# A change to a kernel

A Trainium2 kernel in Tile for eight cores. Each change is traced through the code before it is run; then its result is given, and at the end why.

## The inputs

From the reference program:

~~~python
kernel_name = 'mk_macaron_d2_jaxref_r8_098385'
~~~

The reference program's inputs, by name, type and shape, before any split over the cores:

~~~text
L0_attn_Z_in: bfloat16 [4, 256, 256]
L0_attn_A_l: bfloat16 [32, 32]
L0_attn_r_l: bfloat16 [1]
L0_attn_B_l: bfloat16 [32, 32]
L0_attn_C_l: bfloat16 [32, 32]
L0_ffn_rn_pre1: bfloat16 [256]
L0_ffn_rn_pre2: bfloat16 [256]
L0_ffn_rn_post1: bfloat16 [256]
L0_ffn_rn_post2: bfloat16 [256]
L0_ffn_rn_post: bfloat16 [256]
L0_ffn_w_gate: bfloat16 [256, 1024]
L0_ffn_w_up: bfloat16 [256, 1024]
L0_ffn_w_down: bfloat16 [1024, 256]
L0_ffn_router_w: bfloat16 [256, 8]
L0_ffn_router_scale: bfloat16 [256]
L0_ffn_per_expert_scale: bfloat16 [8]
L0_ffn_we_gate: bfloat16 [8, 256, 128]
L0_ffn_we_up: bfloat16 [8, 256, 128]
L0_ffn_we_down: bfloat16 [8, 128, 256]
L1_attn_w_dkv: bfloat16 [128, 256]
L1_attn_w_q: bfloat16 [256, 256]
L1_attn_w_uk: bfloat16 [256, 128]
L1_attn_w_uv: bfloat16 [256, 128]
L1_attn_w_o: bfloat16 [256, 256]
L1_ffn_wg: bfloat16 [256, 8]
L1_ffn_w1: bfloat16 [8, 128, 256]
L1_ffn_w2: bfloat16 [8, 256, 128]
~~~

## The kernel

This version passes the check below.

~~~python
import numpy as np
from concourse import mybir
import concourse.bass as bass
from concourse.masks import make_identity
from concourse.libnrt import (
    PhysicalAddress,
    get_dma_mask_from_physical,
    logical_to_physical_core_id,
)
BF = mybir.dt.bfloat16
FH = mybir.dt.float16
F32 = mybir.dt.float32
ALU = mybir.AluOpType
ACT = mybir.ActivationFunctionType
AX = mybir.AxisListType
POOL = mybir.EngineType.Pool
ENG = {mybir.EngineType.PE, mybir.EngineType.Activation, mybir.EngineType.DVE, mybir.EngineType.Pool}
NEG = -30000.0
RT = (1.0 + 1e-6) ** -0.5
def input_shard_spec():
    return {"L0_attn_Z_in": (("core_a", "core_b"), "hbm", None)}
def _route(arm, target):
    phys = logical_to_physical_core_id(target, arm.node_id_4)
    pa = PhysicalAddress.from_phys(phys, node_id=arm.node_id_4)
    mask = get_dma_mask_from_physical(arm.pa.phys, pa.phys)
    return dict(pid=pa.pnc, routing_id=pa.rid, dma_engine_mask=mask), bin(mask).count("1")
def _count(arm, source, target):
    a, b = (logical_to_physical_core_id(k, arm.node_id_4) for k in (source, target))
    return bin(get_dma_mask_from_physical(a, b)).count("1")
def kernel(tc, ins, outs):
    nc = tc.nc
    V, S, G, PE = nc.vector, nc.scalar, nc.gpsimd, nc.tensor
    out = outs[0]
    groups = [list(range(8))]
    pcol = np.zeros((8, 128, 4), np.float32)
    for k in range(8):
        half = k % 2
        pcol[k, :, 0] = 1.0
        if half == 0:
            pcol[k, :32, 0] = 0.0
        pcol[k, :, 1] = 1.0 - half
        pcol[k, :, 2] = half
    pcol_d = nc.inline_tensor(pcol, name="pcol_d")
    eps_row = np.zeros((2, 129), np.float16)
    eps_row[:, 0:128] = 1.0
    eps_row[0, 128] = 0.016
    eps_row[1, 128] = 0.016 - np.float64(eps_row[0, 128])
    eps_d = nc.inline_tensor(eps_row, name="eps_d")
    qi, ki = np.meshgrid(np.arange(128), np.arange(128), indexing="ij")
    own = np.where(ki <= qi, ki / 16.0, NEG)
    own_d = nc.inline_tensor(np.stack([own, own.T], 1).astype(np.float16), name="own_d")
    crow = np.zeros((8, 640), np.float16)
    crow[:, 17:128:32] = 1.0
    crow[0::2, 128:] = NEG
    crow[1::2, 128:] = np.tile((np.arange(128) - 128) / 16.0, 4)
    crow_d = nc.inline_tensor(crow, name="crow_d")
    with (
        tc.sbuf_pool(name="w", bufs=1) as W,
        tc.sbuf_pool(name="a", bufs=2) as A,
        tc.sbuf_pool(name="st", bufs=2) as ST,
        tc.psum_pool(name="ps", bufs=1) as PS,
        tc.manual_schedule(engines=ENG),
    ):
        turn = [0]
        def ps(shape, dtype=F32, bank=None):
            if bank is None:
                bank = turn[0] % 8
                turn[0] += 1
            return PS.tile(shape, dtype, tag=f"ps{bank}", name="ps")
        xb = W.tile([128, 256], BF, name="xb")
        wg = W.tile([128, 2, 1024], BF, name="wg")
        wu = W.tile([128, 2, 1024], BF, name="wu")
        eg = W.tile([128, 8, 2, 128], BF, name="eg")
        eu = W.tile([128, 8, 2, 128], BF, name="eu")
        wd = W.tile([128, 8, 256], BF, name="wd")
        ed = W.tile([128, 8, 256], BF, name="ed")
        ident = W.tile([128, 128], FH, name="ident")
        rn0 = W.tile([128, 2], BF, name="rn0")
        rnr = W.tile([1, 2, 256], BF, name="rnr")
        ones = W.tile([1, 128], BF, name="ones")
        rwb = W.tile([128, 2, 8], BF, name="rwb")
        pesr = W.tile([1, 8], BF, name="pesr")
        post = W.tile([128, 3, 256], BF, name="post")
        pc = W.tile([128, 4], F32, name="pc")
        abc = W.tile([32, 3, 32], BF, name="abc")
        rl = W.tile([128, 1], BF, name="rl")
        w1n = W.tile([128, 8, 256], BF, name="w1n")
        w2n = W.tile([128, 8, 2, 128], BF, name="w2n")
        wgr = W.tile([128, 2, 8], BF, name="wgr")
        wqn = W.tile([128, 2, 256], BF, name="wqn")
        won = W.tile([128, 2, 256], BF, name="won")
        wdkvn = W.tile([128, 256], BF, name="wdkvn")
        wukn = W.tile([128, 2, 128], BF, name="wukn")
        wuvn = W.tile([128, 2, 128], BF, name="wuvn")
        bias = W.tile([128, 2, 128], FH, name="bias")
        crow_t = W.tile([1, 640], FH, name="crow_t")
        epsr = W.tile([2, 129], FH, name="epsr")
        dma = nc.sync.dma_start
        dma(out=xb[:], in_=ins["L0_attn_Z_in"].rearrange("a s d -> (a s) d"))
        dma(out=wg[:], in_=ins["L0_ffn_w_gate"].rearrange("(p j) n -> p j n", j=2))
        dma(out=rn0[:], in_=ins["L0_ffn_rn_pre1"].rearrange("(p j) -> p j", j=2))
        for i, k in ((0, "rn_pre2"), (1, "router_scale")):
            dma(out=rnr[:, i, :], in_=ins["L0_ffn_" + k].rearrange("(a n) -> a n", a=1))
        dma(out=wu[:], in_=ins["L0_ffn_w_up"].rearrange("(p j) n -> p j n", j=2))
        dma(out=rwb[:], in_=ins["L0_ffn_router_w"].rearrange("(p j) e -> p j e", j=2))
        dma(out=pesr[:], in_=ins["L0_ffn_per_expert_scale"].rearrange("(a n) -> a n", a=1))
        dma(out=eg[:], in_=ins["L0_ffn_we_gate"].rearrange("e (p j) m -> p e j m", j=2))
        dma(out=eu[:], in_=ins["L0_ffn_we_up"].rearrange("e (p j) m -> p e j m", j=2))
        dma(out=epsr[:], in_=eps_d[:])
        for a in (0, 4):
            dma(out=wd[:, a:a + 4], in_=ins["L0_ffn_w_down"].rearrange("(c p) n -> p c n", p=128)[:, a:a + 4])
        for a, b in ((0, 4), (4, 6), (6, 8)):
            dma(out=ed[:, a:b], in_=ins["L0_ffn_we_down"][a:b].rearrange("e m h -> m e h"))
        for i, k in enumerate(("rn_post1", "rn_post2", "rn_post")):
            dma(out=post[:, i, :], in_=ins["L0_ffn_" + k][:].partition_broadcast(128))
        dma(out=w1n[:], in_=ins["L1_ffn_w1"].rearrange("e h d -> h e d"))
        pid = nc.sync.partition_id()
        dma(out=pc[:], in_=pcol_d[bass.ds(pid, 1), :, :].rearrange("o p c -> (o p) c"))
        dma(out=w2n[:], in_=ins["L1_ffn_w2"].rearrange("e (p j) h -> p e j h", j=2))
        dma(out=wqn[:], in_=ins["L1_attn_w_q"].rearrange("(c p) d -> p c d", p=128))
        dma(out=won[:], in_=ins["L1_attn_w_o"].rearrange("(c p) d -> p c d", p=128))
        dma(out=wdkvn[:], in_=ins["L1_attn_w_dkv"][:, :])
        dma(out=wukn[:], in_=ins["L1_attn_w_uk"].rearrange("(c p) k -> p c k", p=128))
        dma(out=wuvn[:], in_=ins["L1_attn_w_uv"].rearrange("(c p) k -> p c k", p=128))
        dma(out=wgr[:], in_=ins["L1_ffn_wg"].rearrange("(c p) e -> p c e", p=128))
        dma(out=bias[:], in_=own_d[:])
        dma(out=crow_t[:], in_=crow_d[bass.ds(pid, 1), :])
        fz = W.tile([128, 512], BF, name="fz")
        V.memset(fz[:], 0.0)
        V.memset(ones[:], 1.0)
        cen = W.tile([128, 2, 257], BF, name="cen")
        cpow = W.tile([128, 2], F32, name="cpow")
        G.memset(cpow[:], -0.5)
        make_identity(nc, ident[:])
        G.memset(cen[:, :, 0:256], -1.0 / 256)
        G.memset(cen[:, :, 256:257], 1.0 / 256)
        o = W.tile([128, 257], F32, name="o")
        G.memset(o[:, 256:257], 0.016)
        er = W.tile([1, 640], BF, name="er")
        G.memset(er[:], 0.0)
        G.memset(er[:, 127:128], 1.0)
        G.memset(er[:, 639:640], -1e30)
        gt = W.tile([64, 64], FH, name="gt")
        G.memset(gt[:], 0.0)
        negm = W.tile([128, 2, 4, 64], FH, name="negm")
        kb = W.tile([128, 2], F32, name="kb")
        sel = W.tile([128, 128], FH, name="sel")
        va = W.tile([128, 2, 16, 17], FH, name="va")
        zs = W.tile([64, 256], FH, name="zs")
        ckr = W.tile([128, 128], FH, name="ckr")
        every = W.tile([128, 8, 256], BF, name="every")
        dummy = W.tile([128, 2], F32, name="dummy")
        S.activation(out=dummy[:, 0:1], in_=fz[:, 0:1], func=ACT.Gelu_apprx_tanh)
        def fill(n, cols=512, bank=None):
            if n:
                p = ps([128, 512], bank=bank)
                for _ in range(n):
                    PE.matmul(p[:, 0:cols], lhsT=fz[:, 0:128], rhs=fz[:, 0:cols], start=True, stop=True)
        fill(8)
        identb = W.tile([128, 128], BF, name="identb")
        V.tensor_copy(out=identb[:], in_=ident[:])
        for i in range(2):
            V.tensor_reduce(out=kb[:, i:i + 1], in_=ident[:, 16 + i:128:32], axis=AX.X, op=ALU.add)
        V.tensor_copy(out=sel[:], in_=kb[:, 0:1].to_broadcast([128, 128]))
        for c in range(2):
            V.tensor_scalar(out=cen[:, c, c * 128:(c + 1) * 128], in0=ident[:], scalar1=-1.0 / 256, scalar2=None,
                            op0=ALU.add)
        rnf = W.tile([128, 3, 2], F32, name="rnf")
        rwf = W.tile([128, 2, 8], F32, name="rwf")
        rwh = W.tile([128, 2, 2, 8], FH, name="rwh")
        pesh = W.tile([128, 8], F32, name="pesh")
        posth = W.tile([128, 256], F32, name="posth")
        def rsq(i, eps, name, e=G):
            o = ST.tile([128, 1], F32, name=name)
            u = ST.tile([128, 1], F32, name="u")
            e.tensor_scalar(out=u[:], in0=i, scalar1=eps, scalar2=None, op0=ALU.add)
            G.tensor_tensor(out=o[:], in0=u[:], in1=cpow[:, 0:1], op=ALU.pow)
            return o
        def copy(e, out, in_):
            if e is S:
                S.copy(out=out, in_=in_)
            else:
                V.tensor_copy(out=out, in_=in_)
        def stats(x):
            s6 = ST.tile([128, 6], F32, name="s6")
            V.bn_stats(out=s6[:], in_=x)
            mv = ST.tile([128, 2], F32, name="mv")
            V.bn_aggr(out=mv[:], in_=s6[:])
            return mv
        def normed(x, eps):
            mv = stats(x)
            rs = rsq(mv[:, 1:2], eps, "rs", V)
            z = A.tile([128, 256], FH, name="z")
            V.tensor_scalar(out=z[:], in0=x, scalar1=mv[:, 0:1], scalar2=rs[:], op0=ALU.subtract, op1=ALU.mult)
            return z
        def ffn0(x, first, hook1=lambda: None, hook2=lambda: None):
            mv = stats(x)
            rs = rsq(mv[:, 1:2], 1e-11 / (1.0 + 1e-6), "rs", V)
            y = A.tile([128, 256], FH, name="y")
            yv = y[:].rearrange("t (p j) -> t j p", j=2)
            if first:
                V.tensor_scalar(out=y[:], in0=x, scalar1=mv[:, 0:1], scalar2=rs[:], op0=ALU.subtract, op1=ALU.mult)
                V.tensor_scalar(out=rnf[:, 0], in0=rn0[:], scalar1=RT, scalar2=None, op0=ALU.mult)
                yp = ps([128, 2, 128], FH)
                for j in range(2):
                    PE.transpose(yp[:, j, :], yv[:, j, :], ident[:])
            else:
                V.tensor_scalar(out=y[:], in0=x, scalar1=mv[:, 0:1], scalar2=None, op0=ALU.subtract)
                drs = A.tile([128, 128], FH, name="drs")
                V.tensor_scalar(out=drs[:], in0=ident[:], scalar1=rs[:], scalar2=None, op0=ALU.mult)
                yp2 = [ps([128, 128]) for _ in range(2)]
                for j in range(2):
                    PE.matmul(yp2[j][:], lhsT=yv[:, j, :], rhs=drs[:], start=True, stop=True)
                fill(1)
            y1 = A.tile([128, 2, 128], FH, name="y1")
            y2 = A.tile([128, 2, 128], FH, name="y2")
            yr = A.tile([128, 2, 128], FH, name="yr")
            if first:
                for j in range(2):
                    V.tensor_scalar(out=y1[:, j, :], in0=yp[:, j, :], scalar1=rnf[:, 0, j:j + 1], scalar2=None, op0=ALU.mult)
                S.copy(out=yr[:], in_=yp[:])
                rnp = ps([128, 2, 2], bank=7)
                for k in range(2):
                    for j in range(2):
                        PE.matmul(rnp[:, k, j:j + 1], lhsT=rnr[:, k, j::2], rhs=ones[:, 0:1], start=True, stop=True)
                V.tensor_scalar(out=rnf[:, 1:3], in0=rnp[:], scalar1=RT, scalar2=None, op0=ALU.mult)
                for j in range(2):
                    V.tensor_scalar(out=y2[:, j, :], in0=yp[:, j, :], scalar1=rnf[:, 1, j:j + 1], scalar2=None, op0=ALU.mult)
            else:
                V.tensor_scalar(out=y1[:, 0, :], in0=yp2[0][:], scalar1=rnf[:, 0, 0:1], scalar2=None, op0=ALU.mult)
                S.activation(out=y1[:, 1, :], in_=yp2[1][:], func=ACT.Copy, scale=rnf[:, 0, 1:2])
                for j in range(2):
                    S.copy(out=yr[:, j, :], in_=yp2[j][:])
                    V.tensor_scalar(out=y2[:, j, :], in0=yp2[j][:], scalar1=rnf[:, 1, j:j + 1], scalar2=None, op0=ALU.mult)
            if first:
                for j in range(2):
                    V.tensor_scalar(out=rwf[:, j, :], in0=rwb[:, j, :], scalar1=rnf[:, 2, j:j + 1], scalar2=0.0625,
                                    op0=ALU.mult, op1=ALU.mult)
                V.tensor_copy(out=rwh[:, 0], in_=rwf[:])
                V.tensor_tensor(out=rwh[:, 1], in0=rwf[:], in1=rwh[:, 0], op=ALU.subtract)
            def half(b, w, y):
                p = ps([128, 4, 128])
                for i in range(4):
                    for j in range(2):
                        PE.matmul(p[:, i, :], lhsT=w(4 * b + i, j), rhs=y[:, j, :], start=(j == 0), stop=(j == 1))
                return p
            def gelu(p, name="g"):
                g = A.tile([128, 4, 128], FH, name=name)
                S.activation(out=g[:], in_=p[:], func=ACT.Gelu_apprx_tanh)
                return g
            h = A.tile([128, 8, 128], FH, name="h")
            hm = A.tile([128, 8, 128], FH, name="hm")
            affb = A.tile([128, 4, 128], FH, name="affb")
            dg, du = (lambda n, j: wg[:, j, n * 128:(n + 1) * 128]), (lambda n, j: wu[:, j, n * 128:(n + 1) * 128])
            mg, mu = (lambda n, j: eg[:, n, j, :]), (lambda n, j: eu[:, n, j, :])
            lgp = ps([128, 16])
            lg = lgp[:, 0:8]
            def router():
                for i, (j, hl) in enumerate(((0, 0), (0, 1), (1, 0), (1, 1))):
                    PE.matmul(lg, lhsT=yr[:, j, :], rhs=rwh[:, hl, j, :], start=(i == 0), stop=(i == 3))
            if first:
                pg0, pg1, pu0 = half(0, dg, y1), half(1, dg, y1), half(0, du, y1)
                PE.matmul(lgp[:, 8:16], lhsT=ones[:], rhs=pesr[:], start=True, stop=True)
                router()
                pu1 = half(1, du, y1)
                g0, g1 = gelu(pg0), gelu(pg1)
                V.tensor_scalar(out=pesh[:], in0=lgp[:, 8:16], scalar1=0.5, scalar2=None, op0=ALU.mult)
            else:
                pg0, pu0 = half(0, dg, y1), half(0, du, y1)
                router()
                pg1, pu1 = half(1, dg, y1), half(1, du, y1)
                g0 = gelu(pg0)
            top = ST.tile([128, 8], F32, name="top")
            V.max(out=top[:], in_=lg)
            hb = ST.tile([128, 1], F32, name="hb")
            V.tensor_scalar(out=hb[:], in0=top[:, 0:1], scalar1=top[:, 1:2], scalar2=-0.5, op0=ALU.add, op1=ALU.mult)
            th = ST.tile([128, 8], F32, name="th")
            mk = ST.tile([128, 8], F32, name="mk")
            aff = ST.tile([128, 8], FH, name="aff")
            def chosen():
                V.scalar_tensor_tensor(out=mk[:], in0=lg, scalar=top[:, 1:2], in1=pesh[:], op0=ALU.is_ge, op1=ALU.mult)
            if first:
                chosen()
            S.activation(out=th[:], in_=lg, func=ACT.Tanh, bias=hb[:], scale=1.0)
            def weights():
                V.scalar_tensor_tensor(out=aff[:], in0=th[:], scalar=1.0, in1=mk[:], op0=ALU.add, op1=ALU.mult)
            if first:
                V.tensor_tensor(out=h[:, 0:4, :], in0=pu0[:], in1=g0[:], op=ALU.mult)
                weights()
            else:
                V.tensor_tensor(out=h[:, 0:4, :], in0=pu0[:], in1=g0[:], op=ALU.mult)
                chosen()
                weights()
                g1 = gelu(pg1)
            V.tensor_tensor(out=h[:, 4:8, :], in0=pu1[:], in1=g1[:], op=ALU.mult)
            xc = A.tile([128, 256], F32, name="xc0")
            G.tensor_scalar(out=xc[:], in0=x, scalar1=mv[:, 0:1], scalar2=None, op0=ALU.subtract)
            ve = ST.tile([128, 1], F32, name="ve")
            G.tensor_scalar(out=ve[:], in0=mv[:, 1:2], scalar1=1e-5, scalar2=None, op0=ALU.add)
            if first:
                for i, k in enumerate(("A_l", "B_l", "C_l")):
                    G.dma_start(out=abc[:, i, :], in_=ins["L0_attn_" + k][:, :])
                G.dma_start(out=rl[:], in_=ins["L0_attn_r_l"][:].partition_broadcast(128))
                G.memset(wqt[:], 0.0)
                G.memset(wukt[:], 0.0)
                G.memset(va[:, :, :, 16:17], 1.0)
                G.memset(negm[:], 0.0)
            def spread(b):
                pa = ps([128, 4, 128])
                for i in range(4):
                    PE.matmul(pa[:, i, :], lhsT=aff[:, 4 * b + i:4 * b + i + 1].to_broadcast([128, 128]), rhs=ident[:],
                              start=True, stop=True)
                return pa
            def gated(g, w):
                ga = A.tile([128, 4, 128], FH, name="ga")
                V.tensor_tensor(out=ga[:], in0=g[:], in1=w[:], op=ALU.mult)
                return ga
            pgs = half(0, mg, y2)
            gs0 = gelu(pgs, "gs")
            if first:
                pgs = half(1, mg, y2)
                pa0 = spread(0)
                gs1 = gelu(pgs, "gs")
                pa1 = spread(1)
                S.copy(out=affb[:], in_=pa1[:])
            else:
                pa0 = spread(0)
                pa1 = spread(1)
                S.copy(out=affb[:], in_=pa1[:])
                gs1 = gelu(half(1, mg, y2), "gs")
                S.activation(out=dummy[:, 1:2], in_=fz[:, 0:1], func=ACT.Exp)
            ga = [gated(gs0, pa0)]
            if first:
                ga.append(gated(gs1, affb))
            for b in range(2):
                pu = half(b, mu, y2)
                if b and not first:
                    ga.append(gated(gs1, affb))
                V.tensor_tensor(out=hm[:, 4 * b:4 * b + 4, :], in0=pu[:], in1=ga[b][:], op=ALU.mult)
            junk = A.tile([128, 257], F32, name="junk")
            junkv = A.tile([128, 256], F32, name="junkv")
            def square(p, n):
                s = ST.tile([128, 1], F32, name="ss" + n)
                S.activation(out=junk[:, 0:p.shape[1]], in_=p, func=ACT.Square, scale=0.0625,
                             accum_out=s[:])
                return s
            pd = ps([128, 257])
            PE.matmul(pd[:, 256:257], lhsT=epsr[:, 0:128], rhs=epsr[:, 128:129], start=True, stop=True)
            for i in range(8):
                PE.matmul(pd[:, 0:256], lhsT=h[:, i, :], rhs=wd[:, i, :], start=(i == 0), stop=(i == 7))
            sd = square(pd[:], "d")
            rd = ST.tile([128, 1], F32, name="rrd")
            G.tensor_tensor(out=rd[:], in0=sd[:], in1=cpow[:, 0:1], op=ALU.pow)
            t1 = A.tile([128, 256], F32, name="t1")
            V.scalar_tensor_tensor(out=t1[:], in0=pd[:, 0:256], scalar=rd[:], in1=post[:, 0, :], op0=ALU.mult, op1=ALU.mult)
            pm = ps([128, 257])
            PE.matmul(pm[:, 256:257], lhsT=epsr[:, 0:128], rhs=epsr[:, 128:129], start=True, stop=True)
            for i in range(8):
                PE.matmul(pm[:, 0:256], lhsT=hm[:, i, :], rhs=ed[:, i, :], start=(i == 0), stop=(i == 7))
            sm = square(pm[:], "m")
            if first:
                S.activation(out=posth[:], in_=post[:, 2, :], func=ACT.Copy, scale=0.5)
                fill(6, bank=3)
            rm = ST.tile([128, 1], F32, name="rm")
            G.tensor_tensor(out=rm[:], in0=sm[:], in1=cpow[:, 0:1], op=ALU.pow)
            t2 = A.tile([128, 256], F32, name="t2")
            hook1()
            V.tensor_tensor(out=t2[:], in0=pm[:, 0:256], in1=post[:, 1, :], op=ALU.mult)
            V.scalar_tensor_tensor(out=o[:, 0:256], in0=t2[:], scalar=rm[:], in1=t1[:], op0=ALU.mult, op1=ALU.add)
            so = square(o[:], "o")
            ro = ST.tile([128, 1], F32, name="ro")
            G.tensor_tensor(out=ro[:], in0=so[:], in1=cpow[:, 0:1], op=ALU.pow)
            op = A.tile([128, 256], F32, name="op")
            sop = ST.tile([128, 1], F32, name="sop")
            V.scalar_tensor_tensor(out=op[:], in0=o[:, 0:256], scalar=1.0, in1=posth[:], op0=ALU.mult, op1=ALU.mult,
                                   accum_out=sop[:])
            sq = square(op[:], "q")
            nmo = ST.tile([128, 1], F32, name="nmo")
            V.tensor_scalar(out=nmo[:], in0=sop[:], scalar1=-1.0 / 256, scalar2=None, op0=ALU.mult)
            xo = A.tile([128, 256], F32, name="xo")
            def whole():
                V.scalar_tensor_tensor(out=xo[:], in0=op[:], scalar=ro[:], in1=x, op0=ALU.mult, op1=ALU.add)
            cov = ST.tile([128, 1], F32, name="cov")
            nvo = ST.tile([128, 1], F32, name="nvo")
            def spreads():
                V.scalar_tensor_tensor(out=junkv[:], in0=xc[:], scalar=2.0 / 256, in1=op[:], op0=ALU.mult, op1=ALU.mult,
                                       accum_out=cov[:])
            def spreads2():
                V.scalar_tensor_tensor(out=nvo[:], in0=nmo[:], scalar=nmo[:], in1=sq[:], op0=ALU.mult, op1=ALU.subtract)
            def rscale():
                w = ST.tile([128, 1], F32, name="w")
                V.scalar_tensor_tensor(out=w[:], in0=nvo[:], scalar=ro[:], in1=cov[:], op0=ALU.mult, op1=ALU.subtract)
                v = ST.tile([128, 1], F32, name="v")
                V.scalar_tensor_tensor(out=v[:], in0=w[:], scalar=ro[:], in1=ve[:], op0=ALU.mult, op1=ALU.subtract,
                                       reverse1=True)
                vp = ST.tile([128, 1], F32, name="vp")
                V.tensor_scalar(out=vp[:], in0=v[:], scalar1=1e-5, scalar2=None, op0=ALU.max)
                rs = ST.tile([128, 1], F32, name="rs")
                G.tensor_tensor(out=rs[:], in0=vp[:], in1=cpow[:, 0:1], op=ALU.pow)
                return rs
            if first:
                spreads()
                spreads2()
                rs = rscale()
                whole()
                mo = ST.tile([128, 1], F32, name="mo")
                V.scalar_tensor_tensor(out=mo[:], in0=nmo[:], scalar=ro[:], in1=mv[:, 0:1], op0=ALU.mult, op1=ALU.subtract,
                                       reverse1=True)
                z = A.tile([128, 256], FH, name="z")
                V.tensor_scalar(out=z[:], in0=xo[:], scalar1=mo[:], scalar2=rs[:], op0=ALU.subtract, op1=ALU.mult)
                return xo, z
            opc = A.tile([128, 256], FH, name="opc")
            V.tensor_scalar(out=opc[:], in0=op[:], scalar1=nmo[:], scalar2=None, op0=ALU.add)
            dro = A.tile([128, 128], FH, name="dro")
            V.tensor_scalar(out=dro[:], in0=ident[:], scalar1=ro[:], scalar2=None, op0=ALU.mult)
            spreads()
            def late_scale():
                spreads2()
                return rscale()
            return xo, (y, opc, dro), whole, late_scale
        w1t = W.tile([128, 2, 8, 128], BF, name="w1t")
        w2t = W.tile([128, 8, 2, 128], BF, name="w2t")
        wqt = W.tile([128, 2, 4, 128], BF, name="wqt")
        wot = W.tile([128, 2, 257], FH, name="wot")
        wdkvt = W.tile([128, 2, 128], BF, name="wdkvt")
        wukt = W.tile([128, 4, 128], BF, name="wukt")
        wuvt = W.tile([128, 256], BF, name="wuvt")
        def tw1(c):
            p = ps([128, 8, 128], BF)
            for e in range(8):
                PE.transpose(p[:, e, :], w1n[:, e, c * 128:(c + 1) * 128], identb[:])
            return lambda e: copy(e, w1t[:, c], p[:])
        def tw2(b):
            p = ps([128, 4, 2, 128], BF)
            for e in range(4):
                for j in range(2):
                    PE.transpose(p[:, e, j, :], w2n[:, 4 * b + e, j, :], identb[:])
            return lambda e: copy(e, w2t[:, 4 * b:4 * b + 4], p[:])
        def twq():
            p = ps([128, 2, 2, 128], BF)
            for c in range(2):
                for oc in range(2):
                    PE.transpose(p[:, c, oc, :], wqn[:, oc, c * 128:(c + 1) * 128], identb[:])
            def evac():
                for c in range(2):
                    S.activation(out=wqt[:, c].rearrange("d g (i r) -> d (g i) r", r=32)[:, :, 0:16],
                                 in_=p[:, c].rearrange("d o (h r) -> d (o h) r", r=16), func=ACT.Copy, scale=0.25)
            return evac
        def two():
            pp = [ps([128, 257]) for _ in range(2)]
            for c in range(2):
                for oc in range(2):
                    PE.matmul(pp[c][:], lhsT=won[:, oc, c * 128:(c + 1) * 128], rhs=cen[:, oc, :],
                              start=(oc == 0), stop=(oc == 1))
            def evac(e):
                for c in range(2):
                    copy(e, wot[:, c], pp[c][:])
            return evac
        def tkv():
            p = ps([128, 6, 128], BF)
            for c in range(2):
                PE.transpose(p[:, c, :], wdkvn[:, c * 128:(c + 1) * 128], identb[:])
                PE.transpose(p[:, 2 + c, :], wukn[:, c, :], identb[:])
                PE.transpose(p[:, 4 + c, :], wuvn[:, c, :], identb[:])
            def evac(e):
                copy(e, wdkvt[:], p[:, 0:2, :])
                copy(e, wukt[:].rearrange("d g (i r) -> d (g i) r", r=32)[:, :, 0:16],
                     p[:, 2:4, :].rearrange("d o (h r) -> d (o h) r", r=16))
                copy(e, wuvt[:], p[:, 4:6, :].rearrange("d o q -> d (o q)"))
            return evac
        ccx = tc.collective(replica_groups=groups, shared_outs=[zs[32:64, :]], sems=1, stream="x")
        cx = ccx.__enter__()
        mt = W.tile([128, 128], FH, name="mt")
        rd_ = W.tile([128, 1], F32, name="rdm")
        late = []
        def consts():
            gtp = ps([64, 32])
            for i in range(2):
                PE.matmul(gtp[32 * i:32 * i + 32], lhsT=abc[:, 2, :], rhs=abc[:, 1, :], start=True, stop=True)
            atp = ps([32, 32], BF)
            PE.transpose(atp[:], abc[:, 0, :], identb[0:32, 0:32])
            late.extend((gtp, atp, tw1(0), tw1(1), tw2(0), tw2(1)))
        x1, z = ffn0(xb[:], True, consts)
        gtp, atp, e10, e11, e20, e21 = late
        e10(S)
        S.activation(out=rd_[:], in_=rl[:], func=ACT.Copy, scale=pc[:, 0:1])
        S.activation(out=gt[0:32, 0:32], in_=gtp[0:32, :], func=ACT.Copy, scale=pc[0:32, 1:2])
        S.activation(out=mt[:], in_=ident[:], func=ACT.Copy, scale=rd_[:])
        S.activation(out=gt[32:64, 32:64], in_=gtp[32:64, :], func=ACT.Copy, scale=pc[32:64, 2:3])
        V.scalar_tensor_tensor(out=mt[0:32, 0:32], in0=atp[:], scalar=pc[0:32, 1:2], in1=mt[0:32, 0:32],
                               op0=ALU.mult, op1=ALU.add)
        V.tensor_copy(out=zs[0:32, :], in_=z[0:32, :])
        xz = A.tile([128, 256], F32, name="xz")
        n = 0
        for arm in tc.SwitchCoreId([POOL], n=128):
            to, n = _route(arm, arm.logical ^ 1)
            cx.remote_dma(zs[32:64, :], z[0:32, :], remote_sem=cx.sems[0], **to)
        cx.wait_inc(cx.sems[0], n, acquire=[zs[32:64, :]])
        ccx.__exit__(None, None, None)
        cck = tc.collective(replica_groups=groups, shared_outs=[ckr[:]], sems=1, stream="kv")
        ck_ = cck.__enter__()
        e11(S)
        G.tensor_tensor(out=xz[:], in0=x1[:], in1=z[:], op=ALU.add)
        sp = [ps([128, 256]) for _ in range(2)]
        PE.matmul(sp[1][:], lhsT=er[:, 0:128], rhs=er[:, 384:640], start=True, stop=False)
        fill(1)
        zmp = ps([128, 2, 128])
        for c in range(2):
            PE.matmul(zmp[:, c, :], lhsT=z[:, c * 128:(c + 1) * 128], rhs=mt[:], start=True, stop=True)
        zm = A.tile([128, 2, 128], FH, name="zm")
        S.copy(out=zm[:], in_=zmp[:])
        gxp = ps([64, 256])
        PE.matmul(gxp[:], lhsT=gt[:], rhs=zs[:], start=True, stop=True)
        gx = A.tile([64, 256], FH, name="gx")
        V.tensor_copy(out=gx[:], in_=gxp[:])
        eq = twq()
        PE.matmul(sp[0][:], lhsT=zs[:, 0:128], rhs=gx[:], start=True, stop=True)
        PE.matmul(sp[1][:], lhsT=zs[:, 128:256], rhs=gx[:], start=False, stop=True)
        att = A.tile([128, 2, 256], FH, name="att")
        e20(S)
        S.activation(out=att[:, 0, :], in_=sp[0][:], func=ACT.Relu)
        e21(V)
        V.tensor_scalar(out=att[:, 1, :], in0=sp[1][:], scalar1=0.0, scalar2=None, op0=ALU.max)
        fill(1)
        yp = ps([128, 256])
        for c in range(2):
            PE.matmul(yp[:], lhsT=zm[:, c, :], rhs=att[:, c, :], start=(c == 0), stop=(c == 1))
        x2 = A.tile([128, 256], F32, name="x2")
        V.tensor_tensor(out=x2[:], in0=yp[:], in1=xz[:], op=ALU.add)
        eo = two()
        ek = tkv()
        fill(3)
        eq()
        eo(S)
        ek(S)
        x3, (y, opc, dro), whole, rscale = ffn0(x2[:], False)
        xp = [ps([128, 128], bank=b) for b in (3, 7)]
        for c in range(2):
            PE.matmul(xp[c][:], lhsT=y[:, c * 128:(c + 1) * 128], rhs=ident[:], start=True, stop=False)
        fill(8, bank=6)
        for c in range(2):
            PE.matmul(xp[c][:], lhsT=opc[:, c * 128:(c + 1) * 128], rhs=dro[:], start=False, stop=True)
        xt = A.tile([128, 2, 128], FH, name="xt")
        for c in range(2):
            copy((V, S)[c], xt[:, c, :], xp[c][:])
        def cleared(nums):
            banks = [ps([128, 2, 128], bank=b) for b in nums]
            for p in banks:
                PE.matmul(p[:].rearrange("h e t -> h (e t)"), lhsT=fz[:, 0:128], rhs=fz[:, 0:256], start=True, stop=False)
            return banks
        def ffn1(x, xt, xo, rscale, extra, banks, free):
            lg = ps([128, 8], bank=free[0])
            for c in range(2):
                PE.matmul(lg[:], lhsT=xt[:, c, :], rhs=wgr[:, c, :], start=(c == 0), stop=(c == 1))
            top = ST.tile([128, 8], F32, name="top")
            V.max(out=top[:], in_=lg[:])
            mb = ST.tile([128, 8], BF, name="mb")
            V.tensor_scalar(out=mb[:], in0=lg[:], scalar1=top[:, 3:4], scalar2=-1e30, op0=ALU.is_lt, op1=ALU.mult)
            rs = rscale()
            rh = ST.tile([128, 1], F32, name="rh")
            G.tensor_scalar(out=rh[:], in0=rs[:], scalar1=0.5, scalar2=None, op0=ALU.mult)
            h = A.tile([128, 8, 128], FH, name="h")
            where = [(banks[e // 2], e % 2) for e in range(8)]
            def up(es):
                for e in es:
                    p, i = where[e]
                    for c in range(2):
                        PE.matmul(p[:, i, :], lhsT=w1t[:, c, e, :], rhs=xt[:, c, :], start=False, stop=False)
            def drop(es):
                for e in es:
                    p, i = where[e]
                    PE.matmul(p[:, i, :], lhsT=mb[:, e:e + 1].to_broadcast([128, 128]), rhs=identb[:],
                              start=False, stop=(i == p.shape[1] - 1))
            up(range(5))
            drop(range(4))
            up(range(5, 8))
            drop(range(4, 8))
            S.activation(out=h[:, 0:2, :], in_=banks[0][:], func=ACT.Relu)
            S.activation(out=h[:, 2:4, :], in_=banks[1][:], func=ACT.Relu)
            V.tensor_scalar(out=h[:, 4:6, :], in0=banks[2][:], scalar1=0.0, scalar2=None, op0=ALU.max)
            S.activation(out=h[:, 6:8, :], in_=banks[3][:], func=ACT.Relu)
            extra()
            po = ps([128, 2, 128], bank=free[1])
            for e in range(8):
                PE.matmul(po[:].rearrange("t j p -> t (j p)"), lhsT=h[:, e, :], rhs=w2t[:, e].rearrange("h j p -> h (j p)"),
                          start=(e == 0), stop=(e == 7))
            V.scalar_tensor_tensor(out=xo.rearrange("t (p j) -> t j p", j=2), in0=po[:], scalar=rh[:],
                                   in1=x.rearrange("t (p j) -> t j p", j=2), op0=ALU.mult, op1=ALU.add)
        x4 = A.tile([128, 256], F32, name="x4")
        ffn1(x3[:], xt, x4[:], rscale, whole, cleared((0, 1, 2, 5)), (6, 4))
        def masked(v, bank):
            p = ps([128, 4, 128], bank=bank)
            PE.matmul(p[:], lhsT=ident[:], rhs=bias[:, v, :].unsqueeze(1).to_broadcast([128, 4, 128]),
                      start=True, stop=False)
            return p
        p0 = [masked(0, i) for i in range(4)]
        fill(4, bank=6)
        mv = stats(x4[:])
        rs = rsq(mv[:, 1:2], 1e-5, "rs", V)
        z = A.tile([128, 256], FH, name="z")
        V.tensor_scalar(out=z[:], in0=x4[:], scalar1=mv[:, 0:1], scalar2=None, op0=ALU.subtract)
        drs = A.tile([128, 128], FH, name="drs")
        V.tensor_scalar(out=drs[:], in0=ident[:], scalar1=rs[:], scalar2=None, op0=ALU.mult)
        zt = A.tile([128, 2, 128], FH, name="xt")
        for c in range(2):
            xp = ps([128, 128], bank=6 + c)
            PE.matmul(xp[:], lhsT=z[:, c * 128:(c + 1) * 128], rhs=drs[:], start=True, stop=True)
            copy((V, S)[c], zt[:, c, :], xp[:])
        ckp = ps([128, 128], bank=5)
        for c in range(2):
            PE.matmul(ckp[:], lhsT=wdkvt[:, c, :], rhs=zt[:, c, :], start=(c == 0), stop=(c == 1))
        qp = [ps([128, 2, 128], bank=b) for b in (4, 7)]
        for g in range(4):
            for c in range(2):
                PE.matmul(qp[g // 2][:, g % 2, :], lhsT=wqt[:, c, g, :], rhs=zt[:, c, :], start=(c == 0), stop=(c == 1))
        ck = W.tile([128, 128], FH, name="ck")
        V.tensor_copy(out=ck[:], in_=ckp[:])
        qt = W.tile([128, 4, 128], FH, name="qt")
        kts = [W.tile([128, 4, 128], FH, name=f"kt{s}") for s in range(2)]
        kp = [ps([128, 2, 128], bank=b) for b in (6, 5)]
        for g in range(4):
            PE.matmul(kp[g // 2][:, g % 2, :], lhsT=wukt[:, g, :], rhs=ck[:], start=True, stop=True)
        V.tensor_scalar(out=qt[:, 0:2, :], in0=qp[0][:], scalar1=kb[:, 1:2], scalar2=None, op0=ALU.add)
        S.activation(out=qt[:, 2:4, :], in_=qp[1][:], func=ACT.Identity, bias=kb[:, 1:2])
        V.tensor_copy(out=kts[0][:, 0:2, :], in_=kp[0][:])
        S.copy(out=kts[0][:, 2:4, :], in_=kp[1][:])
        kp = ps([128, 4, 128], bank=4)
        PE.matmul(kp[:].rearrange("r g t -> r (g t)"), lhsT=crow_t[:, 0:128], rhs=crow_t[:, 128:640], start=True, stop=False)
        for arm in tc.SwitchCoreId([POOL], n=128):
            to, n = _route(arm, arm.logical ^ 1)
            ck_.remote_dma(ckr[:], ck[:], remote_sem=ck_.sems[0], **to)
        ck_.wait_inc(ck_.sems[0], n, acquire=[ckr[:]])
        cck.__exit__(None, None, None)
        cco = tc.collective(replica_groups=groups, shared_outs=[every[:, 1:8, :]], sems=2, stream="out")
        co = cco.__enter__()
        nmx = [W.tile([128, 16], F32, name=f"nmx{s}") for s in range(2)]
        def scores(p, s, tiles):
            for g in range(4):
                for i in tiles:
                    r = slice(32 * i, 32 * i + 32)
                    PE.matmul(p[i][:, g, :], lhsT=qt[r, g, :], rhs=kts[s][r, g, :], start=(s == 1), stop=(s == 1 or g == 3))
        def rowmax(p, s, i):
            V.tensor_reduce(out=nmx[s][:, 4 * i:4 * i + 4], in_=p[i][:], axis=AX.X, op=ALU.max, negate=True)
        for g in range(4):
            PE.matmul(kp[:, g, :], lhsT=wukt[:, g, :], rhs=ckr[:], start=False, stop=(g == 3))
        scores(p0, 0, range(4))
        fill(1, bank=7)
        S.copy(out=kts[1][:], in_=kp[:])
        p1 = [ps([128, 4, 128], bank=b) for b in (5, 6, 7, 4)]
        scores(p1, 1, (0, 1))
        scores(p1, 1, (2, 3))
        for i in (0, 1):
            rowmax(p0, 0, i)
        vp = ps([128, 2, 16, 16], bank=0)
        for s, src in enumerate((ck, ckr)):
            PE.matmul(vp[:, s].rearrange("t h r -> t (h r)"), lhsT=src[:], rhs=wuvt[:], start=True, stop=True)
        S.copy(out=va[:, :, :, 0:16], in_=vp[:])
        fill(1, bank=1)
        ngt = W.tile([128, 4, 128], FH, name="ngt")
        pts = [W.tile([128, 16, 128], FH, name=f"pt{s}") for s in range(2)]
        def least(k):
            for i in (2 * k, 2 * k + 1):
                rowmax(p1, 1, i)
            V.tensor_tensor(out=negm[:, k].rearrange("q g (i r) -> q i g r", r=32)[:, :, :, 16],
                            in0=nmx[1][:, 8 * k:8 * k + 8].rearrange("q (i g) -> q i g", i=2),
                            in1=nmx[0][:, 8 * k:8 * k + 8].rearrange("q (i g) -> q i g", i=2), op=ALU.min)
        def products(p, s, i, g):
            r = slice(32 * i, 32 * i + 32)
            PE.matmul(p[i][:, g, :], lhsT=kts[s][r, g, :], rhs=qt[r, g, :], start=(s == 1), stop=False)
        def lowered(p, s, i, g):
            r = slice(32 * i, 32 * i + 32)
            PE.matmul(p[i][:, g, :], lhsT=sel[r, :], rhs=ngt[r, g, :], start=False, stop=(s == 1 or g == 3))
        def weigh(k, banks):
            two_ = (2 * k, 2 * k + 1)
            for g in range(4):
                for i in two_:
                    lowered(banks[0], 0, i, g)
            for g in range(4):
                for i in two_:
                    products(banks[1], 1, i, g)
                for i in two_:
                    lowered(banks[1], 1, i, g)
        def started(k, nums):
            two_ = (2 * k, 2 * k + 1)
            p = {i: masked(1, b) for i, b in zip(two_, nums)}
            for g in range(4):
                for i in two_:
                    products(p, 0, i, g)
            return p
        def exps(k, banks, between=lambda: None):
            for i in (2 * k, 2 * k + 1):
                for s in range(2):
                    if (i, s) == (1, 1):
                        between()
                    S.activation(out=pts[s][:, 4 * i:4 * i + 4, :], in_=banks[s][i][:], func=ACT.Exp)
        ao = A.tile([128, 256], FH, name="ao")
        aov = ao[:].rearrange("q (g i r) -> q i g r", i=4, r=16)
        def gather(ov, k, i):
            for g in range(4):
                for s in range(2):
                    PE.matmul(ov[:, i, g, :], lhsT=pts[s][:, 8 * k + 4 * i + g, :], rhs=va[:, s, 4 * g + 2 * k + i, :],
                              start=(s == 0), stop=(s == 1))
        def share(ov, k):
            rc = ST.tile([128, 2, 4], F32, name="rc")
            V.reciprocal(out=rc[:], in_=ov[:, :, :, 16])
            V.tensor_tensor(out=aov[:, 2 * k:2 * k + 2], in0=ov[:, :, :, 0:16],
                            in1=rc[:].unsqueeze(3).to_broadcast([128, 2, 4, 16]), op=ALU.mult)
        def nothing(p, n):
            for _ in range(n):
                PE.matmul(p[:], lhsT=fz[:, 0:128], rhs=fz[:].rearrange("r (g t) -> r g t", g=4), start=False, stop=False)
        own = started(0, (0, 5))
        least(0)
        qa = ps([128, 4, 128], bank=1)
        for g in range(4):
            PE.matmul(qa[0:64, g, :], lhsT=negm[:, 0, g, :], rhs=ident[:], start=True, stop=True)
        S.copy(out=ngt[0:64], in_=qa[0:64])
        for i in (2, 3):
            rowmax(p0, 0, i)
        least(1)
        own1 = started(1, (6, 2))
        ba = [own, {i: ps([128, 4, 128], bank=b) for i, b in ((0, 3), (1, 1))}]
        weigh(0, ba)
        nothing(own1[2], 1)
        qb = [ps([128, 2, 128], bank=b) for b in (7, 4)]
        for g in range(4):
            PE.matmul(qb[g // 2][64:128, g % 2, :], lhsT=negm[:, 1, g, :], rhs=ident[:], start=True, stop=True)
        nothing(own1[2], 1)
        V.tensor_copy(out=ngt[64:128, 0:2], in_=qb[0][64:128])
        exps(0, ba, lambda: S.copy(out=ngt[64:128, 2:4], in_=qb[1][64:128]))
        bb = [own1, {i: ps([128, 4, 128], bank=b) for i, b in ((2, 0), (3, 5))}]
        weigh(1, bb)
        exps(1, bb)
        fill(3, bank=7)
        ov = ps([128, 2, 4, 17], bank=3)
        gather(ov, 0, 0)
        gather(ov, 0, 1)
        share(ov, 0)
        fill(1, bank=7)
        ov = ps([128, 2, 4, 17], bank=1)
        gather(ov, 1, 0)
        gather(ov, 1, 1)
        share(ov, 1)
        banks6 = cleared((6, 2, 5, 0))
        xp = [ps([128, 128], bank=b) for b in (4, 3)]
        for c in range(2):
            PE.matmul(xp[c][:], lhsT=z[:, c * 128:(c + 1) * 128], rhs=ident[:], start=True, stop=False)
        aop = ps([128, 2, 128], FH, bank=7)
        for c in range(2):
            PE.transpose(aop[:, c, :], ao[:, c * 128:(c + 1) * 128], ident[:])
        aot = A.tile([128, 2, 128], FH, name="aot")
        V.tensor_copy(out=aot[:], in_=aop[:])
        xt = A.tile([128, 2, 128], FH, name="xt")
        for o in range(2):
            for c in range(2):
                PE.matmul(xp[o][:], lhsT=wot[:, c, o * 128:(o + 1) * 128], rhs=aot[:, c, :], start=False, stop=(c == 1))
            copy((V, S)[o], xt[:, o, :], xp[o][:])
        op_ = ps([128, 257], bank=1)
        for c in range(2):
            PE.matmul(op_[:], lhsT=aot[:, c, :], rhs=wot[:, c, :], start=(c == 0), stop=(c == 1))
        x5 = A.tile([128, 256], F32, name="x5")
        def scale5():
            V.scalar_tensor_tensor(out=x5[:], in0=op_[:, 0:256], scalar=op_[:, 256:257], in1=x4[:], op0=ALU.add, op1=ALU.add)
            return rsq(stats(x5[:])[:, 1:2], 1e-5, "rs")
        fin = every[:, 0, :]
        ffn1(x5[:], xt, fin, scale5, lambda: None, banks6, (7, 4))
        for arm in tc.SwitchCoreId([POOL, mybir.EngineType.SP], n=128):
            r = arm.logical % 8
            base = arm.logical - r
            if r:
                to, _ = _route(arm, base)
                co.remote_dma(every[:, r, :], fin, remote_sem=co.sems[r // 4], **to)
            else:
                ov_ = out.rearrange("a (h p) d -> p (a h) d", p=128)
                nc.sync.dma_start(out=ov_[:, 0:1], in_=every[:, 0:1])
                co.wait_entry_barrier(synchronizes=[every[:, 1:8, :]])
                for k, (lo, hi) in enumerate(((1, 4), (4, 8))):
                    n = sum(_count(arm, base + q, base) for q in range(lo, hi))
                    co.wait_inc(co.sems[k], n, acquire=[every[:, lo:hi, :]])
                    nc.sync.dma_start(out=ov_[:, lo:hi], in_=every[:, lo:hi])
        cco.__exit__(None, None, None)
~~~

## The check

Each version is built for the chip and then run in the instruction-level simulator with its race detector on. The run must end, and the outputs must be finite and agree with the reference within bounds. A version can fail by a data race, a semaphore race, a deadlock, NaN or inf, wrong values, a read of memory that it has not written, or a refusal by the build. The simulator fills memory that was never written with NaN and refuses most reads of bytes that still belong to an earlier tile. Tile gives a tile its slot at its first write; tiles of one tag take their slots in the order in which the code first writes them, while other ready work may be reordered; a deadlock over slots is found when the kernel is built.

## Change 1, to the kernel above

~~~diff
--- before.py
+++ after.py
@@ -40,6 +40,7 @@
             pcol[k, :32, 0] = 0.0
         pcol[k, :, 1] = 1.0 - half
         pcol[k, :, 2] = half
+        pcol[k, :, 3] = (np.arange(128) - 128) / 16.0 if half else NEG
     pcol_d = nc.inline_tensor(pcol, name="pcol_d")
     eps_row = np.zeros((2, 129), np.float16)
     eps_row[:, 0:128] = 1.0
@@ -49,10 +50,8 @@
     qi, ki = np.meshgrid(np.arange(128), np.arange(128), indexing="ij")
     own = np.where(ki <= qi, ki / 16.0, NEG)
     own_d = nc.inline_tensor(np.stack([own, own.T], 1).astype(np.float16), name="own_d")
-    crow = np.zeros((8, 640), np.float16)
-    crow[:, 17:128:32] = 1.0
-    crow[0::2, 128:] = NEG
-    crow[1::2, 128:] = np.tile((np.arange(128) - 128) / 16.0, 4)
+    crow = np.full((8, 512), NEG, np.float16)
+    crow[1::2] = np.tile((np.arange(128) - 128) / 16.0, 4)
     crow_d = nc.inline_tensor(crow, name="crow_d")
     with (
         tc.sbuf_pool(name="w", bufs=1) as W,
@@ -93,7 +92,7 @@
         wukn = W.tile([128, 2, 128], BF, name="wukn")
         wuvn = W.tile([128, 2, 128], BF, name="wuvn")
         bias = W.tile([128, 2, 128], FH, name="bias")
-        crow_t = W.tile([1, 640], FH, name="crow_t")
+        crow_t = W.tile([1, 512], FH, name="crow_t")
         epsr = W.tile([2, 129], FH, name="epsr")
         dma = nc.sync.dma_start
         dma(out=xb[:], in_=ins["L0_attn_Z_in"].rearrange("a s d -> (a s) d"))
@@ -128,6 +127,8 @@
         fz = W.tile([128, 512], BF, name="fz")
         V.memset(fz[:], 0.0)
         V.memset(ones[:], 1.0)
+        onesh = W.tile([1, 128], FH, name="onesh")
+        V.memset(onesh[:], 1.0)
         cen = W.tile([128, 2, 257], BF, name="cen")
         cpow = W.tile([128, 2], F32, name="cpow")
         G.memset(cpow[:], -0.5)
@@ -143,7 +144,7 @@
         gt = W.tile([64, 64], FH, name="gt")
         G.memset(gt[:], 0.0)
         negm = W.tile([128, 2, 4, 64], FH, name="negm")
-        kb = W.tile([128, 2], F32, name="kb")
+        kb = W.tile([128, 1], F32, name="kb")
         sel = W.tile([128, 128], FH, name="sel")
         va = W.tile([128, 2, 16, 17], FH, name="va")
         zs = W.tile([64, 256], FH, name="zs")
@@ -159,9 +160,8 @@
         fill(8)
         identb = W.tile([128, 128], BF, name="identb")
         V.tensor_copy(out=identb[:], in_=ident[:])
-        for i in range(2):
-            V.tensor_reduce(out=kb[:, i:i + 1], in_=ident[:, 16 + i:128:32], axis=AX.X, op=ALU.add)
-        V.tensor_copy(out=sel[:], in_=kb[:, 0:1].to_broadcast([128, 128]))
+        V.tensor_reduce(out=kb[:], in_=ident[:, 16:128:32], axis=AX.X, op=ALU.add)
+        V.tensor_copy(out=sel[:], in_=kb[:].to_broadcast([128, 128]))
         for c in range(2):
             V.tensor_scalar(out=cen[:, c, c * 128:(c + 1) * 128], in0=ident[:], scalar1=-1.0 / 256, scalar2=None,
                             op0=ALU.add)
@@ -170,8 +170,8 @@
         rwh = W.tile([128, 2, 2, 8], FH, name="rwh")
         pesh = W.tile([128, 8], F32, name="pesh")
         posth = W.tile([128, 256], F32, name="posth")
-        def rsq(i, eps, name, e=G):
-            o = ST.tile([128, 1], F32, name=name)
+        def rsq(i, eps, name, e=G, dtype=F32):
+            o = ST.tile([128, 1], dtype, name=name)
             u = ST.tile([128, 1], F32, name="u")
             e.tensor_scalar(out=u[:], in0=i, scalar1=eps, scalar2=None, op0=ALU.add)
             G.tensor_tensor(out=o[:], in0=u[:], in1=cpow[:, 0:1], op=ALU.pow)
@@ -594,38 +594,39 @@
                       start=True, stop=False)
             return p
         p0 = [masked(0, i) for i in range(4)]
-        fill(4, bank=6)
+        fill(2, bank=6)
         mv = stats(x4[:])
-        rs = rsq(mv[:, 1:2], 1e-5, "rs", V)
+        rs = rsq(mv[:, 1:2], 1e-5, "rsh", V, FH)
         z = A.tile([128, 256], FH, name="z")
         V.tensor_scalar(out=z[:], in0=x4[:], scalar1=mv[:, 0:1], scalar2=None, op0=ALU.subtract)
-        drs = A.tile([128, 128], FH, name="drs")
-        V.tensor_scalar(out=drs[:], in0=ident[:], scalar1=rs[:], scalar2=None, op0=ALU.mult)
         zt = A.tile([128, 2, 128], FH, name="xt")
         for c in range(2):
             xp = ps([128, 128], bank=6 + c)
-            PE.matmul(xp[:], lhsT=z[:, c * 128:(c + 1) * 128], rhs=drs[:], start=True, stop=True)
+            PE.matmul(xp[:], lhsT=z[:, c * 128:(c + 1) * 128], rhs=ident[:], start=True, stop=True)
             copy((V, S)[c], zt[:, c, :], xp[:])
+        rsp = ps([128, 128], bank=4)
+        PE.matmul(rsp[:], lhsT=rs[:].to_broadcast([128, 128]), rhs=ident[:], start=True, stop=True)
+        rsb = A.tile([128, 128], F32, name="rsb")
+        V.tensor_copy(out=rsb[:], in_=rsp[:])
         ckp = ps([128, 128], bank=5)
         for c in range(2):
             PE.matmul(ckp[:], lhsT=wdkvt[:, c, :], rhs=zt[:, c, :], start=(c == 0), stop=(c == 1))
-        qp = [ps([128, 2, 128], bank=b) for b in (4, 7)]
+        qp = [ps([128, 2, 128], bank=b) for b in (6, 7)]
         for g in range(4):
             for c in range(2):
                 PE.matmul(qp[g // 2][:, g % 2, :], lhsT=wqt[:, c, g, :], rhs=zt[:, c, :], start=(c == 0), stop=(c == 1))
         ck = W.tile([128, 128], FH, name="ck")
-        V.tensor_copy(out=ck[:], in_=ckp[:])
+        V.tensor_tensor(out=ck[:], in0=ckp[:], in1=rsb[:], op=ALU.mult)
         qt = W.tile([128, 4, 128], FH, name="qt")
         kts = [W.tile([128, 4, 128], FH, name=f"kt{s}") for s in range(2)]
-        kp = [ps([128, 2, 128], bank=b) for b in (6, 5)]
+        kp = [ps([128, 2, 128], bank=b) for b in (4, 5)]
         for g in range(4):
             PE.matmul(kp[g // 2][:, g % 2, :], lhsT=wukt[:, g, :], rhs=ck[:], start=True, stop=True)
-        V.tensor_scalar(out=qt[:, 0:2, :], in0=qp[0][:], scalar1=kb[:, 1:2], scalar2=None, op0=ALU.add)
-        S.activation(out=qt[:, 2:4, :], in_=qp[1][:], func=ACT.Identity, bias=kb[:, 1:2])
-        V.tensor_copy(out=kts[0][:, 0:2, :], in_=kp[0][:])
-        S.copy(out=kts[0][:, 2:4, :], in_=kp[1][:])
+        for j in range(2):
+            V.tensor_tensor(out=qt[:, 2 * j:2 * j + 2, :], in0=qp[j][:], in1=rsb[:].unsqueeze(1).to_broadcast([128, 2, 128]),
+                            op=ALU.mult)
+            S.copy(out=kts[0][:, 2 * j:2 * j + 2, :], in_=kp[j][:])
         kp = ps([128, 4, 128], bank=4)
-        PE.matmul(kp[:].rearrange("r g t -> r (g t)"), lhsT=crow_t[:, 0:128], rhs=crow_t[:, 128:640], start=True, stop=False)
         for arm in tc.SwitchCoreId([POOL], n=128):
             to, n = _route(arm, arm.logical ^ 1)
             ck_.remote_dma(ckr[:], ck[:], remote_sem=ck_.sems[0], **to)
@@ -638,16 +639,20 @@
             for g in range(4):
                 for i in tiles:
                     r = slice(32 * i, 32 * i + 32)
-                    PE.matmul(p[i][:, g, :], lhsT=qt[r, g, :], rhs=kts[s][r, g, :], start=(s == 1), stop=(s == 1 or g == 3))
+                    PE.matmul(p[i][:, g, :], lhsT=qt[r, g, :], rhs=kts[s][r, g, :], start=False, stop=(g == 3))
         def rowmax(p, s, i):
             V.tensor_reduce(out=nmx[s][:, 4 * i:4 * i + 4], in_=p[i][:], axis=AX.X, op=ALU.max, negate=True)
+        def first_half(bank):
+            p = ps([128, 4, 128], bank=bank)
+            PE.matmul(p[:].rearrange("q g k -> q (g k)"), lhsT=onesh[:], rhs=crow_t[:], start=True, stop=False)
+            return p
+        scores(p0, 0, range(4))
+        p1 = [first_half(b) for b in (5, 6, 7)]
         for g in range(4):
-            PE.matmul(kp[:, g, :], lhsT=wukt[:, g, :], rhs=ckr[:], start=False, stop=(g == 3))
-        scores(p0, 0, range(4))
-        fill(1, bank=7)
+            PE.matmul(kp[:, g, :], lhsT=wukt[:, g, :], rhs=ckr[:], start=True, stop=True)
         S.copy(out=kts[1][:], in_=kp[:])
-        p1 = [ps([128, 4, 128], bank=b) for b in (5, 6, 7, 4)]
         scores(p1, 1, (0, 1))
+        p1.append(first_half(4))
         scores(p1, 1, (2, 3))
         for i in (0, 1):
             rowmax(p0, 0, i)
@@ -692,7 +697,8 @@
                 for s in range(2):
                     if (i, s) == (1, 1):
                         between()
-                    S.activation(out=pts[s][:, 4 * i:4 * i + 4, :], in_=banks[s][i][:], func=ACT.Exp)
+                    S.activation(out=pts[s][:, 4 * i:4 * i + 4, :], in_=banks[s][i][:], func=ACT.Exp,
+                                 bias=pc[:, 3:4] if s else 0.0)
         ao = A.tile([128, 256], FH, name="ao")
         aov = ao[:].rearrange("q (g i r) -> q i g r", i=4, r=16)
         def gather(ov, k, i):
~~~

### Trace

1. Hunks in order.
 - `pcol[..., 3]` gets the key bias of the other half: (k-128)/16 on odd cores, NEG on even.
 - `crow` shrinks to (8, 512) and `crow_t` to [1, 512]; the selector part goes.
 - `onesh` is a new [1, 128] fp16 tile. `kb` drops to one column, and `sel` reads it.
 - `rsq` gets a dtype. The attention norm uses a new tag `rsh` in fp16, `drs` is dropped there, and `rsp` (bank 4) and `rsb` are new.
 - `qp` moves from banks (4, 7) to (6, 7), and the first `kp` pair from (6, 5) to (4, 5). `ck` and `qt` are multiplied by `rsb`.
 - The K=1 seed of the second `kp` goes. `first_half` seeds p1 in banks 5, 6, 7, then 4; `scores` always accumulates; `fill(1, bank=7)` goes.
 - The Exp for s=1 takes `bias=pc[:, 3:4]`.

2. Is the late scale the same algebra? `rsp` = lhsT.T @ rhs with lhsT[t, m] = rs[t] and rhs = ident, so out[m, n] = rs[n]. Columns of `ckp` and `qp` are tokens n, so multiplying by `rsb` scales each token. Before, `drs` scaled the columns of zt by the same rs. K and V both come from the scaled `ck`, and `ckr` receives the peer's scaled `ck`. Rounding rs to fp16 costs about 2^-12 relative per token, small beside the bf16 weights. Nothing after this needs a normalised zt: the later `xp` uses `z`, which was already centred only.

3. Is the key bias preserved? Formerly row 17 of each 32 in `qt` was 1 and in `kts[1]` carried crow. Now `wqt` and `wukt` are memset to 0 in rows 16..31, so those rows of `qt` and `kts` are 0. For the maxima, first_half writes 1 * crow_t[g*128+k] to every query, then the four g slices add q.k. In the transposed products the partition is the key, so `pc[:, 3:4]` adds (k-128)/16 for key k. At key 0 this is -8 and at key 127 it is -1/16, matching crow[0] and crow[127]. On even cores the bias is -30000 in both (30000 is 16*1875, exact in fp16), and Exp gives 0. For s=0 the bias is 0.0, and `masked(1, b)` already carries the own bias. Closed.

4. Is the row-16 lowering intact? `kb` sums `ident[:, 16:128:32]`, giving 1 on rows 16, 48, 80, 112. `sel` copies that, and `ngt` row 16 of each tile is written from `negm[..., 16]`. `least` takes the min of the negated maxima, with the bias included in nmx[1]. The common maximum is subtracted in both halves. Closed.

5. PSUM flags. first_half has start=True over 128 partitions and 512 columns, setting all the bits; `scores` with start=False adds. Bank 4 `kp` now uses start=True per g. Each g is one matmul, so clearing the bank's bits destroys no data. Before, `kp` accumulated onto crow; that seed was removed together with its start=False. p0 keeps its masked seed.

6. Bank order, tag by tag, each with one slot.
 - Bank 4: po of ffn1 (read by V for x4), rsp (read by V into rsb), kp[0] (read by S into kts[0]), second kp (S into kts[1]), p1[3].
 - Bank 5: ffn1's banks[3], ckp (V), kp[1] (S), p1[0].
 - Bank 6: fill, xp c=0 (V), qp[0] (V), p1[1].
 - Bank 7: xp c=1 (S), qp[1] (V), p1[2].
 Second kp is created before p1[3] and also first written before it, and its reader `S.copy(out=kts[1]...)` is traced before `p1.append(first_half(4))`.

7. Can the orders cycle? PE: xp, rsp, ckp, qp, kp pair, p0 scores, seeds 5/6/7, kp, p1 scores. V: zt[0], rsb, ck, qt halves. S: zt[1], kts[0] halves, kts[1]. PE's rsp waits for Pool's pow, whose input is V's `u`, earlier than everything here. PE's kp pair waits for V's ck, which waits only for rsp and ckp. The seed in bank 7 waits for V's qt[2:4], which waits for qp[1], earlier on PE. The Pool send of ck waits for V's write of ck. The `p1` list has three entries when tiles (0, 1) are used, and four before (2, 3). No cycle.

8. Row tiles. `scores` uses rows 32i..32i+31, while first_half has K=1 at partition 0, row tile 0. The Trainium skill says TensorE writes from different row tiles into one bank and quadrant can collide, and queue order alone does not separate them.
 - i=0, bank 5: same row tile.
 - i=1, bank 6, and i=2, bank 7: the four K=128 `kp` matmuls lie between, and the scores wait for S's copy of their result. MATMULs complete in order, so the seeds are finished.
 - i=3, bank 4: first_half(4) from row 0, then g=0 i=2 into bank 7, then g=0 i=3 from row 96 into bank 4. kts[1] is already ready, so no wait falls between them. The i=2 matmul in between is itself a 32-row tile and may overlap both.
 This is a real exposure on silicon. Whether the simulator models row-tile overlap within one engine's queue is not shown. Its data and values follow PE order. This remains a possible fault, not a certain one.

9. Operand legality. The `ck` and `qt` multiplies read one PSUM and one SBUF tensor and write SBUF, one PSUM input each. Pool's pow reads and writes SBUF only. `rs[:].to_broadcast` as lhsT has the form already used with `aff`. `onesh` and `crow_t` are both fp16 on one partition. The ACTIVATE bias is a [128, 1] fp32 SBUF operand. `pc` is fully written by its DMA, column 3 included, and `onesh` by memset, both long before use. The starts of these operands lie in quadrant 0.

10. Semaphores and memory. The `kv` exchange still sends `ck` after its V write and waits with the same n before `ckr` is read. `rsb` adds 1 KiB over two buffers, and `onesh` is offset by the smaller `crow_t`; growth is negligible. The reads of `ckr` follow `acquire=[ckr[:]]`.

11. Weighing. Algebra, accumulation bits, slot order and operands all close. The riskiest new access is first_half(4) followed by the row-tile-3 scores in bank 4. For values it is closed by PE program order and start=False; as a bank conflict it stays open. The forecast is a pass, with a PSUM bank conflict as the main alternative.

Verdict before the run: it passes the check (chance of passing: 70 in 100).

### Result

The version failed with a data race.

~~~text
concourse.bass_interp.WorkerRaceCondition: Worker process crashed during simulation: 1 (exit code 1), 2 (exit code 1)
Worker 1 raised bass_rust.PsumBankConflict: PSUM bank conflict (core 0): PE WRITE(ps_1226) and the earlier PE WRITE(ps_1226) both use PSUM bank 5, partitions 0-31, and nothing orders them: the earlier instruction is PE instruction #758 and engine PE is only synchronized with PE instructions through #740. PSUM collision: two Tensor Engine matmuls from different row tiles (stationary operands at SBUF partitions 0 and 96, tiling mode 32x128) write the same PSUM bank quadrant (partitions 0-127 and 0-127) without ordering. The PE array runs different row tiles of one tiling mode concurrently; on tr [cut]
Prior Instruction I-1227 :  PE Matmult out=[dt.float32@ps_1226_set:[[512, 128], [1, 512]]] in=[dt.float16@crow_t_134_set:[[512, 1], [1, 512]], dt.float16@onesh_171_set:[[128, 1], [1, 128]]] start_tensor_calc=True stop_tensor_calc=False tile_size=(32, 128) tile_position=(0, 0) ldweights=False  layer=timed_kernel
Current Instruction I-1229 :  PE Matmult out=[dt.float32@ps_1226_set:[[512, 128], [1, 128]]] in=[dt.float16@kt1_1044_set+49152:[[512, 32], [1, 128]], dt.float16@qt_1042_set+49152:[[512, 32], [1, 128]]] start_tensor_calc=False stop_tensor_calc=False tile_size=(32, 128) tile_position=(96, 0) ldweights=False  layer=timed_kernel
Prior Instruction Traceback:
File "kernel.py", line 655, in kernel
p1.append(first_half(4))
File "kernel.py", line 647, in first_half
PE.matmul(p[:].rearrange("q g k -> q (g k)"), lhsT=onesh[:], rhs=crow_t[:], start=True, stop=False)
~~~

## Trying a fix

Step 8 found this: I-1227 is `first_half(4)`, K=1 in row tile 0; I-1229 is the tile-3 score at row 96, same bank (printed as 5), with PE synchronized only through #740, before #758. Seeding every p1 bank over all 128 rows, as `masked` does, removes the mismatch.

~~~diff
--- before.py
+++ after.py
@@ -51,7 +51,4 @@
     own = np.where(ki <= qi, ki / 16.0, NEG)
     own_d = nc.inline_tensor(np.stack([own, own.T], 1).astype(np.float16), name="own_d")
-    crow = np.full((8, 512), NEG, np.float16)
-    crow[1::2] = np.tile((np.arange(128) - 128) / 16.0, 4)
-    crow_d = nc.inline_tensor(crow, name="crow_d")
     with (
         tc.sbuf_pool(name="w", bufs=1) as W,
@@ -93,5 +90,4 @@
         wuvn = W.tile([128, 2, 128], BF, name="wuvn")
         bias = W.tile([128, 2, 128], FH, name="bias")
-        crow_t = W.tile([1, 512], FH, name="crow_t")
         epsr = W.tile([2, 129], FH, name="epsr")
         dma = nc.sync.dma_start
@@ -124,10 +120,7 @@
         dma(out=wgr[:], in_=ins["L1_ffn_wg"].rearrange("(c p) e -> p c e", p=128))
         dma(out=bias[:], in_=own_d[:])
-        dma(out=crow_t[:], in_=crow_d[bass.ds(pid, 1), :])
         fz = W.tile([128, 512], BF, name="fz")
         V.memset(fz[:], 0.0)
         V.memset(ones[:], 1.0)
-        onesh = W.tile([1, 128], FH, name="onesh")
-        V.memset(onesh[:], 1.0)
         cen = W.tile([128, 2, 257], BF, name="cen")
         cpow = W.tile([128, 2], F32, name="cpow")
@@ -491,4 +484,6 @@
                                op0=ALU.mult, op1=ALU.add)
         V.tensor_copy(out=zs[0:32, :], in_=z[0:32, :])
+        pch = W.tile([128, 1], FH, name="pch")
+        V.tensor_copy(out=pch[:], in_=pc[:, 3:4])
         xz = A.tile([128, 256], F32, name="xz")
         n = 0
@@ -645,5 +640,6 @@
         def first_half(bank):
             p = ps([128, 4, 128], bank=bank)
-            PE.matmul(p[:].rearrange("q g k -> q (g k)"), lhsT=onesh[:], rhs=crow_t[:], start=True, stop=False)
+            PE.matmul(p[:], lhsT=pch[:].to_broadcast([128, 128]), rhs=ident[:].unsqueeze(1).to_broadcast([128, 4, 128]),
+                      start=True, stop=False)
             return p
         scores(p0, 0, range(4))
~~~

The seed now gives out[q, g, k] = pch[k], the same bias, exact in fp16, for all four banks. It occupies all rows, and `started` already follows such a `masked` seed with 32-row products in the passing kernel. Both broadcast forms are in use elsewhere, and `pch` costs little space. The later bias on Exp and the fp16 scale have not been compared with the reference yet, so a hidden value error is the main risk. Chance of passing: 87 in 100.

The patched version passed the check.

The run confirms that the full-height seeds in all four p1 banks remove the conflict and keep the outputs within bounds, though the patched version was not run on a chip. It is a cure that adds no wait between the seeds and the scores. It gives up the `crow_t` row and its DMA for a small `pch` copy on V. The seeds with tags `ps5`, `ps6` and `ps7` share `first_half` and become full-height too, though they had no such conflict: the first is followed by scores of its own row tile, and the scores in the other two waited for the copy of `kp`. No other printed place needs the change.

## Why change 1 failed

The deciding rule stands in the message and in the Trainium skill's PSUM page: different row tiles of one tiling mode may not write one bank quadrant at the same time, and software must order them. A chip would be harmed too: that page reports error 1004 at 4 or more fp32 columns per matmul, and silently wrong sums at 1-2. Before the change the p1 scores had no seed, and the K=1 seed in `kp` was followed in that tile only by K=128 matmuls; the scores that later took its bank waited for S's copy of `kp`.

The trace in hindsight. Step 8 found the exact pair, then discounted it: "Whether the simulator models row-tile overlap within one engine's queue is not shown", and "not a certain one". The check counts a PSUM bank conflict as a data race. The code shows no wait between `first_half(4)` and the row-96 score, because `kts[1]` is already ready. With the rule that step 8 quotes, that should have decided the forecast for a failure.

Step 8's "Its data and values follow PE order" gives no safety: the check rejects the unordered pair whatever the values are. On a chip, queue order does not protect the values of such a pair either. Step 11 leans on the same argument with "closed by PE program order", and still forecasts a pass while it leaves the bank conflict open.

The four K=128 `kp` matmuls that step 8 credits for banks 6 and 7 are indeed missing between `first_half(4)` and the bank 4 score, which agrees with the pair in the message.

The algebra of step 2 and the bias values of step 3 hold. The patched version keeps the late scale and the Exp bias, and forms the seed for the maxima from the same `pc` column.

To carry over. When two matmuls that use only part of the array's rows write the same bank quadrant, whether or not one of them is a seed, compare their tiling modes and the start partitions of their stationary operands. If the tiling mode is the same and the row tiles differ, PE queue order is not enough, and the pair counts as a conflict unless something orders it.
